# A change to a kernel

A Trainium2 kernel in Tile for eight cores. Each change is traced through the code before it is run; then its result is given, and at the end why.

## The inputs

From the reference program:

~~~python
kernel_name = 'mk_conv_seq_d2_conv_nchw256_8c8d96'
~~~

The reference program's inputs, by name, type and shape, before any split over the cores:

~~~text
x: bfloat16 [4, 256, 64, 64]
L0_conv_w1: bfloat16 [128, 256, 7, 7]
L0_conv_b1: bfloat16 [128]
L0_conv_w2: bfloat16 [49, 128, 1, 1]
L0_conv_b2: bfloat16 [49]
L1_conv_w1: bfloat16 [64, 256, 1, 1]
L1_conv_g1: bfloat16 [64]
L1_conv_b1: bfloat16 [64]
L1_conv_w2: bfloat16 [64, 64, 3, 3]
L1_conv_g2: bfloat16 [64]
L1_conv_b2: bfloat16 [64]
L1_conv_w3: bfloat16 [256, 64, 1, 1]
L1_conv_g3: bfloat16 [256]
L1_conv_b3: bfloat16 [256]
~~~

## The kernel

This version passes the check below.

~~~python
from contextlib import ExitStack
import ml_dtypes
import numpy as np
from concourse import bass, mybir
from concourse.kernels.custom_comms.operand import get_peer_info
from concourse.libnrt import ArmIdentity
BF = mybir.dt.bfloat16
F32 = mybir.dt.float32
ALU = mybir.AluOpType
ACT = mybir.ActivationFunctionType
ET = mybir.EngineType
AX = mybir.AxisListType
EPS = 1e-5
PAIRS = [((1, 1), (1, 2)), ((2, 1), (2, 2)), ((1, 3), (2, 3)), ((3, 1), (3, 2)), ((3, 3),)]
NT = {1: 4, 2: 4, 3: 3}
BOTH, TOP, BOT = 0, 1, 2
PHASE = {
    (0, 0): [(0, BOTH), (1, BOTH)],
    (0, 1): [(0, BOT), (1, BOT), (2, BOTH)],
    (1, 0): [(1, BOTH), (3, BOTH)],
    (1, 1): [(1, BOT), (2, BOT), (3, BOT), (4, BOTH)],
}
def input_shard_spec():
    return {
        "x": (("core_a", "core_b"), None, None, None),
    }
def _consts():
    bf = ml_dtypes.bfloat16
    ident = np.eye(128, dtype=np.float32)
    zsel = np.zeros((128, 8, 15, 32), np.float32)
    for u in range(7):
        for v in range(7):
            for s in range(8):
                for wi in range(32):
                    if (wi - s + 3) % 8 == v:
                        zsel[u * 7 + v, s, u + 4, wi] = 1
    mask = np.zeros((128, 2, 16), np.float32)
    for q in range(128):
        for fw in range(2):
            for wl in range(16):
                mask[q, fw, wl] = abs(q % 32 - (2 * wl + fw)) <= 3
    fold = np.zeros((128, 3, 49), np.float32)
    for k in range(49):
        fold[k, BOTH, k] = fold[64 + k, BOTH, k] = 1
        fold[k, TOP, k] = 1
        fold[64 + k, BOT, k] = 1
    cb = np.concatenate([ident, mask.reshape(128, 32), fold.reshape(128, 147)], 1).astype(bf)
    selp = np.zeros((128, 3), np.float32)
    for r in range(8):
        selp[2 * r, 0], selp[2 * r, 1], selp[2 * r + 1, 2] = 1 / 16, -1 / 16, 1 / 16
    sel3 = np.zeros((128, 6), np.float32)
    for r in range(8):
        for t in range(2):
            n = 1 / 16384 if t else 1 / 8
            sel3[8 * r + 2 * t, 3 * t], sel3[8 * r + 2 * t, 3 * t + 1] = n, -n
            sel3[8 * r + 2 * t + 1 : 8 * r + 2 + 5 * t, 3 * t + 2] = n
    cf = np.concatenate([selp, sel3], 1).astype(np.float32)
    hm = np.ones((2, 128, 2), np.float32)
    hm[0, 64:, 0] = 0
    hm[1, :64, 1] = 0
    return cb, cf, zsel[:49].reshape(49, -1).astype(bf), hm
def kernel(tc, ins, outs):
    nc = tc.nc
    out = outs[0]
    es = ExitStack()
    cb_np, cf_np, z_np, hm_np = _consts()
    cb_d = nc.inline_tensor(cb_np, name="cbf")
    cf_d = nc.inline_tensor(cf_np, name="cf32")
    z_d = nc.inline_tensor(z_np, name="zsel")
    hm_d = nc.inline_tensor(hm_np, name="hmask")
    by_logical = {ArmIdentity(k, n=128).logical: ArmIdentity(k, n=128) for k in range(128)}
    pid = nc.partition_id()
    half = pid % 2
    pp = es.enter_context(tc.sbuf_pool(name="persist", bufs=1))
    RN = [pp.tile([128, 3, 512 * n], BF, name=f"near{k}") for k, n in enumerate((1, 1, 2, 2, 2))]
    RF = [pp.tile([128, 4, 512], BF, name=f"far{k}") for k in range(8)]
    ev = [pp.tile([16 if i < 2 else 64, 128], F32, name=f"every{i}") for i in range(3)]
    stt = [pp.tile([128, 32], F32, name=f"stat{i}") for i in range(3)]
    W = pp.tile([128, 4, 2, 350], BF, name="W")
    WO = pp.tile([128, 3, 2, 500], BF, name="WO")
    EH = [pp.tile([128, 64], F32, name=f"eh{i}") for i in range(2)]
    cc = es.enter_context(
        tc.collective(
            replica_groups=[list(range(8))],
            shared_outs=[t[:] for t in (W, WO, *RN, *RF, *ev, *EH)],
            sems=21,
        )
    )
    sem_st, sem_halo, sem_n, sem_f = cc.sems[0:3], cc.sems[3], cc.sems[4:9], cc.sems[9:17]
    sem_w = cc.sems[17:21]
    cb = pp.tile([128, 128], BF, name="cb")
    cm = pp.tile([128, 32 + 147], BF, name="cm")
    cf = pp.tile([128, 9], F32, name="cf")
    zs = pp.tile([49, 8, 15, 32], BF, name="zs")
    hmask = pp.tile([128, 2], F32, name="hmask_t")
    ident = cb[:]
    mask = cm[:, 0:32].rearrange("p (a b) -> p a b", a=2)
    fold = cm[:, 32:179].rearrange("p (a b) -> p a b", a=3)
    selp, sel3 = cf[:, 0:3], cf[:, 3:9]
    xT = pp.tile([128, 4, 6, 256], BF, name="xT")
    w2T = pp.tile([128, 64], BF, name="w2T")
    w2Tp = pp.tile([128, 128], BF, name="w2Tp")
    bcol = pp.tile([128, 1], F32, name="bcol")
    w1cT = pp.tile([128, 2, 64], BF, name="w1cT")
    w3T = pp.tile([128, 256], BF, name="w3T")
    dgG = pp.tile([128, 2, 128], BF, name="dgG")
    w3dz = pp.tile([128, 2, 2, 128], BF, name="w3dz")
    w3z = pp.tile([128, 2, 256], BF, name="w3z")
    WB = pp.tile([128, 2, 3, 128], BF, name="WB")
    gb = pp.tile([128, 8], F32, name="gb")
    wp = es.enter_context(tc.sbuf_pool(name="wpool", bufs=2))
    dp = es.enter_context(tc.sbuf_pool(name="dpool", bufs=1))
    ps = es.enter_context(tc.psum_pool(name="ps", bufs=1))
    psB = es.enter_context(tc.psum_pool(name="psB", bufs=3))
    wide = []
    fixed = {}
    def bank(name, dt=F32):
        if name in fixed:
            return ps.tile([128, 512], dt, name=name, tag=fixed[name])
        if wide:
            wide.append(0)
            i = len(wide) % 5
            if i < 2:
                return ps.tile([128, 512 if dt == F32 else 1024], dt, name=name, tag=f"acc{i}")
        return psB.tile([128, 512 if dt == F32 else 1024], dt, name=name, tag="b")
    acc = {}
    wz = pp.tile([128, 512], BF, name="wz")
    epst = pp.tile([128, 1], F32, name="epst")
    def warm(n):
        b = bank("warm")
        for _ in range(n):
            nc.tensor.matmul(b[:], wz[:, 0:128], wz[:], start=True, stop=True)
    early_cm = tc.sbuf_pool(name="early", bufs=1)
    ep = early_cm.__enter__()
    xr = [ep.tile([128, 48, 64], BF, name=f"xr{m}") for m in range(2)]
    ras = [
        [
            RF[3 * m + a][:].rearrange("p a b -> p (a b)")[:, 0:1672].rearrange("p (i h w) -> p i h w", i=11, h=2)
            for a in range(3)
        ]
        for m in range(2)
    ]
    ms = tc.manual_schedule(engines={ET.PE, ET.DVE, ET.Activation, ET.SP, ET.Pool})
    ms.__enter__()
    for h in range(2):
        nc.vector.memset(xr[h][:, 0:8, :], 0.0)
        nc.vector.memset(xr[h][:, 40:48, :], 0.0)
    nc.gpsimd.memset(WB[:], 0.0)
    nc.gpsimd.memset(w3dz[:], 0.0)
    nc.gpsimd.memset(w3z[:], 0.0)
    for t in ras[0] + ras[1]:
        nc.gpsimd.memset(t[:, :, :, 0:6], 0.0)
        nc.gpsimd.memset(t[:, :, :, 70:76], 0.0)
    x = ins["x"]
    def block(slot):
        return slice(128 * slot, 128 * slot + 128)
    def load_x(m):
        nc.sync.dma_start(
            out=xr[m][:, bass.ds(8 - 6 * half, 38), :],
            in_=x[0, block(m), bass.ds(half * 26, 38), :],
        )
    w1d = ins["L0_conv_w1"]
    w1t = ep.tile([128, 32, 49], BF, name="w1raw")
    def load_w1():
        nc.sync.dma_start(
            out=w1t[:].rearrange("o (s c) t -> o s (c t)", s=2),
            in_=w1d.rearrange("o (s c) u v -> o s (c u v)", s=2)[:, :, bass.ds(pid * 784, 784)],
        )
    w2raw = ep.tile([49, 128], BF, name="w2raw")
    b1c = ep.tile([128, 1], BF, name="b1c")
    b2c = ep.tile([128, 1], BF, name="b2c")
    nc.vector.memset(wz[:], 0.0)
    nc.vector.memset(epst[:], EPS)
    for t in stt:
        nc.gpsimd.memset(t[:], 0.0)
    nc.vector.memset(w2T[:], 0.0)
    nc.vector.memset(w2Tp[:], 0.0)
    nc.vector.memset(b2c[:], 0.0)
    load_w1()
    nc.scalar.dma_start(out=cb[:], in_=cb_d[:, 0:128])
    nc.scalar.dma_start(out=w2raw[:], in_=ins["L0_conv_w2"].rearrange("k o a b -> k (o a b)"))
    load_x(0)
    w1c = ep.tile([64, 256], BF, name="w1c")
    nc.sync.dma_start(out=w1c[:], in_=ins["L1_conv_w1"].rearrange("o c a b -> o (c a b)"))
    w2c = ep.tile([64, 64, 9], BF, name="w2c")
    nc.sync.dma_start(
        out=w2c[:].rearrange("o i t -> o (i t)"), in_=ins["L1_conv_w2"].rearrange("o i a b -> o (i a b)")
    )
    w3c = ep.tile([128, 2, 64], BF, name="w3c")
    nc.sync.dma_start(out=w3c[:], in_=ins["L1_conv_w3"].rearrange("(m o) c a b -> o m (c a b)", m=2))
    nc.sync.dma_start(out=b1c[:], in_=ins["L0_conv_b1"].rearrange("(o a) -> o a", a=1))
    nc.sync.dma_start(out=b2c[64:113, :], in_=ins["L0_conv_b2"].rearrange("(o a) -> o a", a=1))
    load_x(1)
    nc.sync.dma_start(out=cm[:], in_=cb_d[:, 128:307])
    nc.sync.dma_start(out=cf[:], in_=cf_d[:, :])
    nc.sync.dma_start(out=hmask[:], in_=hm_d[bass.ds(half, 1), :, :].rearrange("a p c -> p (a c)"))
    gbr = ep.tile([128, 8], BF, name="gbr")
    for i, nm in enumerate(("g1", "b1", "g2", "b2")):
        for h in range(2):
            nc.sync.dma_start(
                out=gbr[h * 64 : h * 64 + 64, i : i + 1],
                in_=ins["L1_conv_" + nm].rearrange("(o a) -> o a", a=1),
            )
    for i, nm in enumerate(("g3", "b3")):
        for m in range(2):
            nc.sync.dma_start(
                out=gbr[:, 4 + 2 * i + m : 5 + 2 * i + m],
                in_=ins["L1_conv_" + nm][block(m)].rearrange("(o a) -> o a", a=1),
            )
    nc.sync.dma_start(out=zs[:].rearrange("p a b c -> p (a b c)"), in_=z_d[:, :])
    dummy = ep.tile([128, 1], F32, name="dummy")
    nc.scalar.copy(dummy[:], epst[:])
    warm(4)
    pw = bank("pw2", BF)
    nc.tensor.transpose(pw[:, 0:49], w2raw[:, :], ident[0:49, 0:49])
    nc.vector.tensor_copy(w2T[:, 0:49], pw[:, 0:49])
    nc.vector.tensor_copy(w2Tp[:, 64:113], pw[:, 0:49])
    warm(4)
    def make_bias():
        pb = bank("pbias")
        nc.tensor.matmul(pb[:, 0:1], w2Tp[:], b1c[:], start=True, stop=True)
        nc.vector.tensor_tensor(bcol[:], pb[:, 0:1], b2c[:], ALU.add)
    G = {}
    Ws = [ep.tile([128, w], BF, name=f"Ws{i}") for i, w in enumerate((350, 500))]
    EVEN, ODD = (0, 4, 2, 6), (1, 5, 3)
    pf = [ps.tile([128, 512], F32, name="pfuse", tag=t) for t in ("acc0", "acc3")]
    def fuse_sum(i, g, col, taps):
        for n, (u, v) in enumerate(taps):
            nc.tensor.matmul(
                pf[i][32 * g : 32 * g + 32, col : col + 50],
                w1t[:, :, 7 * u + v],
                w2T[:, 0:50],
                start=(n == 0),
                stop=(n == len(taps) - 1),
                skip_group_check=True,
            )
    def fuse(i):
        for g in range(4 - i):
            for v in range(7):
                fuse_sum(i, g, 50 * v, [((ODD if i else EVEN)[g], v)])
    def fuse_evac(i, g0, g1, eng):
        p = slice(32 * g0, 32 * g1)
        eng(Ws[i][p, 0:350], pf[i][p, 0:350])
    def fuse_pairs():
        sv = Ws[1][0:96, 0:350].rearrange("p (v k) -> p v k", k=50)
        nc.vector.tensor_tensor(
            Ws[1][0:96, 350:500].rearrange("p (v k) -> p v k", k=50), sv[:, 0:6:2], sv[:, 1:6:2], ALU.add
        )
    inc_w = {}
    SENDS = [(W[:, 0:2], 0, 0, 2), (W[:, 2:4], 0, 2, 4), (WO[:], 1, 0, 3)]
    def send_weights(k):
        to, i, g0, g1 = SENDS[k]
        inc_w[k] = cc.remote_dma_broadcast_einops(
            to.rearrange("p u s f -> p (u s) f"),
            Ws[i][32 * g0 : 32 * g1],
            remote_sem=sem_w[k],
            repeat="R (q c) f -> S (R c) q f",
            sizes=dict(q=2 * (g1 - g0)),
        )
    def wait_weights(k):
        cc.wait_inc(sem_w[k], inc_w[k], acquire=[SENDS[k][0]])
    GE = {}
    def fuse_sums(m, part):
        wv = W[:, :, m]
        add = nc.vector.tensor_tensor
        def fold2(dst, src):
            sv = src.rearrange("p u (v k) -> p u v k", k=50)
            add(dst.rearrange("p u (v k) -> p u v k", k=50), sv[:, :, 0:6:2], sv[:, :, 1:6:2], ALU.add)
        def pairsum(name, n, bufs=2):
            return wp.tile([128, n, 150], BF, name=name, bufs=bufs)
        if part == -1:
            ge = pairsum("GE", 4, 1)
            GE[m] = ge
            fold2(ge[:, 0:2], wv[:, 0:2])
        elif part == 0:
            ge = GE[m]
            fold2(ge[:, 2:4], wv[:, 2:4])
            xs = wp.tile([128, 2, 350], BF, name="XS")
            add(xs[:], wv[:, 0:2], wv[:, 2:4], ALU.add)
            gx = pairsum("GX", 2, 1)
            fold2(gx[:], xs[:])
            G[m, 1] = [(wv[:, 0], ge[:, 0]), (wv[:, 1], ge[:, 1])], [(wv[:, 2], ge[:, 2]), (wv[:, 3], ge[:, 3])], [
                (xs[:, 0], gx[:, 0]),
                (xs[:, 1], gx[:, 1]),
            ]
        elif part == 1:
            us = wp.tile([128, 3, 350], BF, name="US")
            add(us[:], wv[:, 0:3], WO[:, :, m, 0:350], ALU.add)
            gu = pairsum("GU", 3, 1)
            fold2(gu[:], us[:])
            lvl2(m, 2, 2, (1,))
            zs_ = wp.tile([128, 2, 350], BF, name="ZS")
            add(zs_[:, 0], us[:, 0], us[:, 2], ALU.add)
            add(zs_[:, 1], us[:, 1], wv[:, 3], ALU.add)
            gz = pairsum("GZ", 2, 1)
            fold2(gz[:], zs_[:])
            G[m, 2] = [(us[:, 0], gu[:, 0]), (us[:, 1], gu[:, 1])], [(us[:, 2], gu[:, 2]), G[m, 1][1][1]], [
                (zs_[:, 0], gz[:, 0]),
                (zs_[:, 1], gz[:, 1]),
            ]
        else:
            wo = [(WO[:, i, m, 0:350], WO[:, i, m, 350:500]) for i in range(3)]
            x3 = wp.tile([128, 500], BF, name="X3")
            add(x3[:], WO[:, 0, m], WO[:, 2, m], ALU.add)
            G[m, 3] = [wo[0], wo[1]], [wo[2]], [(x3[:, 0:350], x3[:, 350:500]), wo[1]]
    def weight(m, a, b, psi, n, mv):
        if psi >= 3:
            psi, n = ((0, 0), (1, 0), (0, 1))[n]
        row, g = G[m, a][psi][n]
        if b == 2:
            src, j = (row, 6) if mv == 3 else (g, mv)
        else:
            src, j = row, 2 * mv + (b == 3)
        w = 64 if 50 * j + 64 <= src.shape[-1] else 50
        return src[:, 50 * j : 50 * j + w]
    D = {}
    OB = {1: 6, 2: 6, 3: 5}
    def blocks(t, a):
        ob = OB[a]
        return t[:, 0 : 11 if a < 3 else 10], t[:, 0:5], t[:, 1 : ob], t[:, ob : ob + 5]
    def dtag(m, a, b):
        if 3 not in (a, b):
            return f"D{a}{b}"
        if a == 3 and b < 3:
            return f"D{1 + m}{b}"
        return f"D{min(a, 2) if b == 3 and a < 3 else a}3_{m}"
    def rows(m, a):
        xm = xr[m][:, 2:46].rearrange("p (i f) w -> p i f w", f=4)
        t = ras[m][a - 1]
        for par in range(2):
            o = par * OB[a]
            n = 5 if par or a == 3 else 6
            dst = t[:, o : o + n, :, 6:70]
            lo = slice(par, par + 2 * n - 1, 2)
            hi = slice(par + 1, par + 2 * n, 2)
            if a == 1:
                nc.vector.tensor_tensor(dst, xm[:, lo, 0:2, :], xm[:, lo, 2:4, :], ALU.subtract)
            elif a == 2:
                nc.scalar.copy(dst, xm[:, lo, 2:4, :])
            else:
                nc.vector.tensor_tensor(dst, xm[:, hi, 0:2, :], xm[:, lo, 2:4, :], ALU.subtract)
    def cols(m, a, b, eng=None):
        eng = eng or nc.vector
        d = dp.tile([128, 11, 4, 19], BF, name=f"D{a}{b}", tag=dtag(m, a, b) + ("x" if (m, a, b) == (1, 2, 1) else ""))
        n = 11 if a < 3 else 10
        src = ras[m][a - 1][:, 0:n].rearrange("p i h w -> p (i h) w").rearrange("p g (j f) -> p g f j", f=4)
        dst = d[:, 0:n].rearrange("p i (h w) j -> p (i h) w j", h=2)
        def tap(off, cnt=19):
            return src[:, :, off % 4 : off % 4 + 2, off // 4 : off // 4 + cnt]
        if b == 1:
            eng.tensor_tensor(dst, tap(0), tap(2), ALU.subtract)
        else:
            eng.memset(d[:, :, :, 18:19], 0.0)
            eng.tensor_tensor(dst[:, :, :, 0:18], tap(4, 18), tap(2, 18), ALU.subtract)
        D[m, a, b] = d
    def lvl2(m, a, b, which=(0, 1), eng=None):
        eng = eng or nc.vector
        src = ras[m][a - 1] if b == 2 else D[m, a, b][:]
        v = src.rearrange("p i c j -> p i (c j)")
        ob = OB[a]
        n3 = ob - 1
        w = 152 if b == 2 else 76
        for psi in which:
            n = n3 if psi else 5
            d = dp.tile([128, 5, w], BF, name=f"E{a}{b}{psi}", tag=f"E{psi}" + dtag(m, a, b))
            eng.tensor_tensor(d[:, 0:n], v[:, psi : psi + n], v[:, ob : ob + n], ALU.subtract)
            D[m, a, b, psi] = d
    def moving(m, a, b, psi, n, mv):
        if psi >= 2:
            src = ras[m][a - 1] if b == 2 else D[m, a, b][:]
            v = src.rearrange("p i c j -> p i (c j)")
            if psi == 2:
                n += OB[a]
            else:
                i = psi - 3 + n
                n = i // 2 + i % 2 * OB[a]
        else:
            v = D[m, a, b, psi]
        v = v[:, n : n + 4]
        if b == 2:
            return v.rearrange("p i (h j f) -> p (i h) f j", h=2, f=4)[:, :, 2:4, mv : mv + 16]
        return v.rearrange("p i (c j) -> p i c j", c=4)[:, :, :, mv : mv + 16]
    def make_xT(m, cs=range(4)):
        xv = xr[m].rearrange("p (r h) (w f) -> p h f r w", h=2, f=2)
        for c in cs:
            if (m, c) in ((0, 3), (1, 0), (1, 1)):
                b = ps.tile([128, 1024], BF, name="pxT", tag=f"acc{2 + m + c - 3 * (1 - m)}")
            else:
                b = bank("pxT", BF)
            for k in range(6):
                for q in range(4):
                    nc.tensor.transpose(
                        b[32 * q : 32 * q + 32, k * 128 : k * 128 + 128], xv[:, c // 2, c % 2, 4 * k + q, :], ident
                    )
            dst = xT[:, c, :, m * 128 : m * 128 + 128]
            src = b[:, 0:768].rearrange("p (k c) -> p k c", k=6)
            nc.scalar.copy(dst, src)
    TAG13 = ("acc0", "acc2", "acc3", "acc0", "acc2")
    SLOT2 = (("a", 0), ("a", 1), ("b", 0), ("c", 0))
    TAG2 = {"a": "acc1", "b": "acc4", "c": "acc1"}
    acc2 = {}
    NH = {1: (2, 2, 2), 2: (2, 2, 2), 3: (2, 1, 2)}
    def accv(k, h, b, psi):
        if psi == 2:
            g, half2 = SLOT2[k]
            v = acc2[g][h * 64 : h * 64 + 64, 256 * half2 : 256 * half2 + 256]
        else:
            v = acc[k][h * 64 : h * 64 + 64, :].rearrange("p (k s x) -> p k s x", k=4, s=2)[:, :, psi % 3]
            if b == 2:
                return v.rearrange("p k (h f j) -> p k h f j", h=2, f=2)
            return v.rearrange("p k (c j) -> p k c j", c=4)
        if b == 2:
            return v.rearrange("p (g f j) -> p g f j", f=2, j=16)
        return v.rearrange("p (k c j) -> p k c j", c=4, j=16)
    started = set()
    def conv(m, k, lo=0, hi=None):
        if k not in acc:
            acc[k] = ps.tile([128, 512], F32, name=f"acc{k}", tag=TAG13[k])
            if k < 4 and SLOT2[k][0] not in acc2:
                g = SLOT2[k][0]
                acc2[g] = ps.tile([128, 512], F32, name=f"accP{k}", tag=TAG2[g])
        taps = [
            [(p, psi, n, mv) for psi in range(3) for n in range(NH[p[0]][psi]) for mv in range(NT[p[1]])]
            for p in PAIRS[k]
        ]
        if len(taps) == 2:
            seq = [(h, *t) for both in zip(*taps) for h, t in enumerate(both)]
        else:
            seq = [
                (i % 2, (3, 3), 3 + so, mu, mv)
                for i, (so, mu, mv) in enumerate((so, mu, mv) for so in range(2) for mu in range(3) for mv in range(3))
            ]
        for i, (h, (a, b), psi, n, mv) in enumerate(seq):
            if not lo <= i < (len(seq) if hi is None else hi):
                continue
            key = (h, SLOT2[k][0] if psi == 2 else k)
            dst = accv(k, h, b, psi)
            mov = moving(m, a, b, psi, n, mv)
            if b == 2 and psi != 2:
                mov = mov.rearrange("p (k h) f j -> p k h f j", h=2)
            wt = weight(m, a, b, psi, n, mv)
            nc.tensor.matmul(
                dst[0 : wt.shape[-1]],
                wt,
                mov,
                start=key not in started,
                stop=m == 1,
                skip_group_check=True,
            )
            started.add(key)
    w3d = pp.tile([128, 2, 2, 64], BF, name="w3d")
    w2d = pp.tile([64, 9, 2, 64], BF, name="w2d")
    def prep():
        for h in range(2):
            nc.scalar.copy(w3d[:, :, h, :], w3c[:])
        for h in range(2):
            nc.scalar.copy(w2d[:, :, h, :], w2c[:].rearrange("o i t -> o t i"))
        pw1 = bank("pw1c", BF)
        for m in range(2):
            nc.tensor.transpose(
                pw1[:, m * 64 : m * 64 + 64], w1c[:, m * 128 : m * 128 + 128], ident[0:64, 0:64]
            )
        nc.scalar.copy(w1cT[:].rearrange("p m o -> p (m o)"), pw1[:, 0:128])
    PW = []
    def prep2():
        pw2 = ps.tile([128, 1024], BF, name="pw2c", tag="acc2")
        pw3 = ps.tile([128, 1024], BF, name="pw3c", tag="acc4")
        for m in range(2):
            nc.tensor.transpose(
                pw3[:, m * 128 : m * 128 + 128], w3d[:, m].rearrange("o h c -> o (h c)"), ident
            )
        for t in range(9):
            nc.tensor.transpose(
                pw2[:, t * 64 : t * 64 + 64], w2d[:, t].rearrange("o h i -> o (h i)"), ident[0:64, 0:64]
            )
        nc.scalar.copy(w3T[:], pw3[:, 0:256])
        PW.append(pw2)
    def prep2b():
        tv = PW[0][:, 0:576].rearrange("p (y x o) -> p y x o", y=3, x=3)
        for lo, bl, col, y in ((0, 0, 0, 1), (0, 0, 64, 0), (0, 1, 64, 2), (64, 0, 0, 0), (64, 1, 0, 2), (64, 1, 64, 1)):
            hp = slice(lo, lo + 64)
            nc.vector.tensor_copy(WB[hp, bl, :, col : col + 64], tv[hp, y])
    P = {}
    def evacP(k):
        p = RN[k][:, 2, :] if k < 2 else lp.tile([128, 512], BF, name=f"P{k}")[:]
        if k == 4:
            nc.scalar.copy(p, acc[k][:])
            P[k] = p
            return
        p2 = dp.tile([128, 256], F32, name="pair2", bufs=2)
        g, half2 = SLOT2[k]
        src = acc2[g][:, 256 * half2 : 256 * half2 + 256]
        if k == 1:
            nc.scalar.activation(p2[:], src, ACT.Identity, bias=bcol[:])
        else:
            nc.scalar.copy(p2[:], src)
        nc.vector.tensor_tensor(
            p.rearrange("p (k s x) -> p k s x", k=4, s=2),
            acc[k][:].rearrange("p (k s x) -> p k s x", k=4, s=2),
            p2[:].rearrange("p (k x) -> p k x", k=4).unsqueeze(2).to_broadcast([128, 4, 2, 64]),
            ALU.add,
        )
        P[k] = p
    fuse(0)
    fuse_evac(0, 0, 2, nc.scalar.copy)
    fuse_evac(0, 2, 4, nc.vector.tensor_copy)
    send_weights(0)
    send_weights(1)
    fuse(1)
    fuse_evac(1, 0, 3, nc.scalar.copy)
    rows(0, 1)
    fuse_pairs()
    send_weights(2)
    rows(0, 2)
    cols(0, 2, 1, nc.gpsimd)
    lvl2(0, 2, 2, (0,), nc.gpsimd)
    cols(0, 1, 1)
    lvl2(0, 1, 1, (0,))
    lvl2(0, 1, 2, (0,))
    lvl2(0, 1, 1, (1,))
    make_xT(0)
    make_xT(1)
    wait_weights(0)
    fuse_sums(0, -1)
    lvl2(0, 1, 2, (1,))
    wait_weights(1)
    fuse_sums(0, 0)
    conv(0, 0)
    lvl2(0, 2, 1, eng=nc.gpsimd)
    rows(1, 1)
    lvl2(1, 1, 2, (0,), nc.gpsimd)
    wait_weights(2)
    fuse_sums(0, 1)
    rows(1, 2)
    prep()
    make_bias()
    conv(0, 1)
    cols(1, 1, 1)
    lvl2(1, 1, 2, (1,), nc.gpsimd)
    cols(1, 2, 1, nc.gpsimd)
    lvl2(1, 1, 1)
    lvl2(1, 2, 2, (0,), nc.gpsimd)
    cols(0, 1, 3, nc.gpsimd)
    fuse_sums(1, -1)
    fuse_sums(1, 0)
    conv(1, 0)
    fuse_sums(0, 2)
    cols(0, 2, 3)
    lvl2(1, 2, 1)
    fuse_sums(1, 1)
    cols(1, 1, 3, nc.gpsimd)
    conv(1, 1)
    cols(1, 2, 3)
    lvl2(0, 1, 3)
    lvl2(0, 2, 3)
    fuse_sums(1, 2)
    rows(0, 3)
    evacP(0)
    evacP(1)
    lvl2(1, 1, 3)
    lvl2(1, 2, 3)
    rows(1, 3)
    for h in range(2):
        nc.scalar.copy(w3dz[:, :, h, 64 * h : 64 * h + 64], w3c[:])
    nc.scalar.copy(gb[:], gbr[:])
    early_cm.__exit__(None, None, None)
    lp = es.enter_context(tc.sbuf_pool(name="late", bufs=1, reuse_waits="tile"))
    spare = [RF[6][:, 0:2], RF[6][:, 2:4], RF[7][:, 0:2], RF[7][:, 2:4], RN[0][:, 0:2], RN[1][:, 0:2]]
    spare = [
        t.rearrange("p a b -> p (a b)").rearrange("p (r t c w) -> p r t c w", r=2, t=4, c=4) for t in spare
    ]
    A = [spare[0:3], spare[3:6]]
    Y = lp.tile([128, 2, 32, 64], BF, name="Y")
    S = lp.tile([128, 17, 66], BF, name="S")
    AT = {}
    SM = {}
    def phaseL(fh, fw):
        L = bank("L")
        lst = PHASE[fh, fw]
        for t in range(4):
            for i, (k, f) in enumerate(lst):
                nc.tensor.matmul(
                    L[:, t * 49 : t * 49 + 49],
                    P[k][:, t * 128 : t * 128 + 128],
                    fold[:, f],
                    start=(t == 0 and i == 0),
                    stop=(i == len(lst) - 1),
                    skip_group_check=True,
                )
        Lv = L[:, 0:196].rearrange("p (t k) -> p t k", t=4)
        mx = lp.tile([128, 4], F32, name="mx", bufs=2)
        nc.vector.tensor_reduce(mx[:], Lv, axis=AX.X, op=ALU.max, negate=True)
        e = lp.tile([128, 4, 49], F32, name="e", bufs=2)
        sm = lp.tile([128, 4], F32, name="sm", bufs=2)
        for t in range(4):
            nc.scalar.activation(
                e[:, t], Lv[:, t], ACT.Exp, bias=mx[:, t : t + 1], accum_out=sm[:, t : t + 1]
            )
        SM[fh, fw] = (e, sm)
    def phaseN(fh, fw):
        e, sm = SM[fh, fw]
        nc.vector.reciprocal(sm[:], sm[:])
        at = lp.tile([128, 4, 49], BF, name="at", bufs=3)
        nc.vector.tensor_tensor(at[:], e[:], sm[:].unsqueeze(2).to_broadcast([128, 4, 49]), ALU.mult)
        AT[fh, fw] = at
    def phaseT(fh, fw):
        at = AT[fh, fw]
        pt = bank("pat", BF)
        for t in range(4):
            nc.tensor.transpose(pt[0:49, t * 128 : t * 128 + 128], at[:, t, :], ident)
        aT = lp.tile([49, 8, 4, 16], BF, name="aT", bufs=2)
        nc.scalar.copy(aT[:].rearrange("p a b c -> p (a b c)"), pt[0:49, 0:512])
        AT[fh, fw] = aT
    def phaseG(fh, fw, bs=(1, 0, 2)):
        aT = AT[fh, fw]
        for b in bs:
            rhs_ok = [rh for rh in range(2) if (2 * rh + fh, b) not in ((0, 2), (3, 0))]
            G = bank("G")
            Gv = G[:].rearrange("p (r t c j s) -> p r t c j s", r=2, t=4, c=4, j=4)
            av = aT[:].rearrange("p (t r) c (j s) -> p r t c s j", r=2, s=4)
            for rh in rhs_ok:
                r = 2 * rh + fh
                for s4 in range(4):
                    s = 2 * s4 + fw
                    ri = 4 * (b - 1) - r + 7
                    nc.tensor.matmul(
                        Gv[:, rh, :, :, :, s4],
                        zs[0:49, s, ri : ri + 4, :].rearrange("p a b -> p (a b)"),
                        av[:, rh, :, :, s4, :],
                        start=True,
                        stop=True,
                        skip_group_check=True,
                    )
            r0, r1 = rhs_ok[0], rhs_ok[-1] + 1
            n = (r1 - r0) * 16
            nc.vector.tensor_tensor(
                A[fh][b][:, r0:r1].rearrange("p r t c (w f) -> p f (r t c) w", f=2)[:, fw],
                G[:, r0 * 256 : r1 * 256].rearrange("p (g w) -> p g w", w=16),
                mask[:, fw].unsqueeze(1).to_broadcast([128, n, 16]),
                ALU.mult,
            )
    def conv1(dst, hp, row, i0, n, p0, first):
        for m in range(2):
            nc.tensor.matmul(
                dst[hp * 64 : hp * 64 + 64, p0 * 64 : (p0 + n) * 64],
                w1cT[:, m, :],
                Y[:, m].rearrange("p (i f) w -> p i f w", f=4)[:, i0 : i0 + n, row, :],
                start=(m == 0 and first),
                stop=(m == 1),
                skip_group_check=True,
            )
    npy = [0]
    def involute(fh, parts=((0, 0, 0), (1, 0, 1), (0, 1, 0), (1, 1, 1))):
        for m, tp, on_act in parts:
            if True:
                b = ps.tile([128, 512], F32, name="py", tag=("acc4", "acc2", "acc3")[npy[0] % 3])
                npy[0] += 1
                bv = b[:].rearrange("p (t r h w f) -> p t h f r w", t=2, r=2, h=2, f=2)
                first = True
                for db in (1, 0, 2):
                    for t2 in range(2):
                        t = tp * 2 + t2
                        for c in range(4):
                            rs = slice(0, 2)
                            if (fh, db) == (0, 2):
                                rs = slice(1, 2)
                            if (fh, db) == (1, 0):
                                rs = slice(0, 1)
                            nc.tensor.matmul(
                                bv[:, t2, c // 2, c % 2, rs, :],
                                xT[:, c, t + db, m * 128 : m * 128 + 128],
                                A[fh][db][:, rs, t, c, :],
                                start=first,
                                stop=(db == 2),
                                skip_group_check=True,
                            )
                            first = False
                dst = Y[:, m].rearrange("p (g f) w -> p g (f w)", f=4)[
                    :, 4 * tp : 4 * tp + 4, 128 * fh : 128 * fh + 128
                ]
                src = b[:].rearrange("p (g w) -> p g w", g=4)
                if on_act == 2:
                    nc.scalar.copy(dst[:, 0:2], src[:, 0:2])
                    nc.vector.tensor_copy(dst[:, 2:4], src[:, 2:4])
                elif not on_act:
                    nc.vector.tensor_copy(dst, src)
                else:
                    nc.scalar.copy(dst, src)
    cols(0, 3, 1, nc.gpsimd)
    cols(1, 3, 1, nc.gpsimd)
    cols(0, 3, 3, nc.gpsimd)
    cols(1, 3, 3, nc.gpsimd)
    for m in range(2):
        nc.gpsimd.tensor_scalar(dgG[:, m], ident, gb[:, 4 + m : 5 + m], None, ALU.mult)
    nc.gpsimd.memset(S[:, :, 0:1], 0.0)
    nc.gpsimd.memset(S[:, :, 65:66], 0.0)
    conv(0, 2, 0, 24)
    conv(0, 2, 24)
    phaseL(0, 0)
    lvl2(0, 3, 2)
    lvl2(0, 3, 1)
    phaseN(0, 0)
    conv(1, 2)
    evacP(2)
    lvl2(1, 3, 2)
    lvl2(1, 3, 1)
    conv(0, 3, 0, 16)
    phaseT(0, 0)
    conv(0, 3, 16, 30)
    phaseL(0, 1)
    conv(0, 3, 30)
    phaseG(0, 0, (1,))
    conv(1, 3, 0, 12)
    phaseN(0, 1)
    phaseG(0, 0, (0,))
    conv(1, 3, 12, 24)
    phaseG(0, 0, (2,))
    conv(1, 3, 24)
    evacP(3)
    phaseT(0, 1)
    conv(0, 4)
    phaseL(1, 0)
    conv(1, 4, 0, 6)
    phaseG(0, 1, (1,))
    phaseN(1, 0)
    conv(1, 4, 6)
    evacP(4)
    wide.append(0)
    phaseG(0, 1, (0, 2))
    phaseT(1, 0)
    phaseL(1, 1)
    involute(0, ((0, 0, 1),))
    phaseN(1, 1)
    phaseG(1, 0, (1, 0))
    involute(0, ((1, 0, 1),))
    phaseG(1, 0, (2,))
    phaseT(1, 1)
    involute(0, ((0, 1, 1),))
    phaseG(1, 1, (1, 0, 2))
    involute(0, ((1, 1, 1),))
    wide.clear()
    involute(1, ((0, 0, 0), (1, 0, 1), (0, 1, 0), (1, 1, 1)))
    HX = [ps.tile([128, 512], F32, name="HX0", tag="acc0"), psB.tile([128, 512], F32, name="HX1", tag="b")]
    HZ = [ps.tile([128, 512], F32, name="HZ0", tag="acc1"), psB.tile([128, 512], F32, name="HZ1", tag="b")]
    fixed.update(warm="acc3", pg0="acc4")
    conv1(HZ[0], 0, 0, 1, 4, 0, True)
    conv1(HX[0], 1, 1, 0, 4, 0, True)
    bs0 = lp.tile([128, 4, 6], F32, name="bs0")
    conv1(HX[0], 0, 2, 0, 4, 0, True)
    conv1(HZ[0], 1, 3, 0, 4, 0, True)
    conv1(HZ[1], 0, 0, 5, 3, 0, True)
    conv1(HZ[1], 0, 0, 0, 1, 3, False)
    conv1(HX[1], 1, 1, 4, 4, 0, True)
    nc.vector.bn_stats(bs0[:, 0], HX[0][:, 0:256])
    nc.vector.bn_stats(bs0[:, 1], HZ[0][:, 0:256])
    conv1(HX[1], 0, 2, 4, 4, 0, True)
    conv1(HZ[1], 1, 3, 4, 4, 0, True)
    edge = lp.tile([128, 64], F32, name="edge")
    nc.vector.bn_stats(bs0[:, 2], HX[1][:, 0:256])
    nc.scalar.copy(edge[:], HZ[1][:, 192:256])
    prep2()
    nc.vector.bn_stats(bs0[:, 3], HZ[1][:, 0:256])
    ms.__exit__(None, None, None)
    pe_only = es.enter_context(ExitStack())
    pe_only.enter_context(tc.manual_schedule(engines={ET.PE, ET.DVE, ET.Activation}))
    def small(n, cols, name):
        return lp.tile([n, cols], F32, name=name)
    def stats_exchange(i, j):
        rows = small(128, 32, f"rows{i}")
        nc.vector.transpose(rows[:], stt[i][:])
        return cc.remote_dma_broadcast_einops(
            ev[i][:],
            rows[0 :: 32 // j],
            remote_sem=sem_st[i],
            repeat="R (q j) f -> S (R j) (q f)",
            sizes=dict(q=4, j=j),
        )
    def bn_finish(i, bs, step=16):
        st = stt[i]
        nc.vector.bn_aggr(st[:, 0 : 2 * step : step], bs[:].rearrange("p a b -> p (a b)"))
        mean, var = st[:, 0:1], st[:, step : step + 1]
        nc.vector.scalar_tensor_tensor(var, mean, mean, var, ALU.mult, ALU.add)
    def bn_affine(i):
        pg = bank(f"pg{i}")
        nc.tensor.matmul(pg[:, 0:3], ev[i][:], selp[0:16, :], start=True, stop=False, skip_group_check=True)
        for h in range(2):
            nc.tensor.matmul(
                pg[64 * h : 64 * h + 64, 0:3],
                ev[i][:, 64 - 64 * h : 128 - 64 * h],
                selp[0:16, :],
                start=False,
                stop=True,
                skip_group_check=True,
            )
        v = small(128, 1, f"v{i}")
        sc = small(128, 1, f"sc{i}")
        bi = small(128, 1, f"bi{i}")
        nc.vector.tensor_scalar(v[:], pg[:, 1:2], pg[:, 0:1], pg[:, 2:3], ALU.mult, ALU.add)
        nc.scalar.activation(v[:], v[:], ACT.Abs_reciprocal_sqrt, bias=epst[:])
        nmg = small(128, 1, f"nmg{i}")
        nc.vector.tensor_tensor(nmg[:], pg[:, 1:2], gb[:, 2 * i : 2 * i + 1], ALU.mult)
        nc.vector.scalar_tensor_tensor(bi[:], nmg[:], v[:], gb[:, 2 * i + 1 : 2 * i + 2], ALU.mult, ALU.add)
        nc.vector.tensor_tensor(sc[:], v[:], gb[:, 2 * i : 2 * i + 1], ALU.mult)
        return sc, bi
    for arm in tc.SwitchCoreId([ET.Pool], n=128):
        peer = by_logical[arm.logical ^ 1]
        info = get_peer_info(arm.pa, peer.pa)
        for n in range(2):
            hp = slice(64 * n, 64 * n + 64)
            cc.remote_dma(
                EH[1 - n][hp],
                edge[hp],
                remote_sem=sem_halo,
                pid=info.peer_pid,
                routing_id=info.peer_routing_id,
                dma_engine_mask=info.peer_dma_mask,
            )
    for n in range(2):
        hp = slice(64 * n, 64 * n + 64)
        nc.gpsimd.tensor_copy(EH[n][hp], edge[hp])
    bn_finish(0, bs0)
    inc0 = stats_exchange(0, 2)
    prep2b()
    warm(7)
    for h in range(2):
        nc.gpsimd.tensor_copy(w3z[64 * h : 64 * h + 64, h, :], w3T[64 * h : 64 * h + 64, :])
    cc.wait_inc(sem_st[0], inc0, acquire=[ev[0][:]])
    cc.wait_inc(sem_halo, 32, acquire=[e[:] for e in EH])
    sc, bi = bn_affine(0)
    warm(4)
    xv = [t[:, 0:256].rearrange("p (i w) -> p i w", i=4) for t in HX]
    zv = [t[:, 0:256].rearrange("p (i w) -> p i w", i=4) for t in HZ]
    def act_aff(dst, src):
        nc.scalar.activation(dst, src, ACT.Relu, bias=bi[:], scale=sc[:])
    rows_of = {
        "odd0": (S[:, 5:8:2, 1:65], xv[0][:, 2:4]),
        "even0": (S[:, 4:9:2, 1:65], zv[0][:, 1:4]),
        "odd1": (S[:, 9:16:2, 1:65], xv[1]),
        "even1": (S[:, 10:15:2, 1:65], zv[1][:, 0:3]),
        "top": (S[:, 1:4:2, 1:65], xv[0][:, 0:2]),
        "two": (S[:, 2:3, 1:65], zv[0][:, 0:1]),
    }
    def aff(g):
        nc.vector.tensor_scalar(*rows_of[g], sc[:], bi[:], ALU.mult, ALU.add)
    def clip(g):
        nc.vector.tensor_scalar(rows_of[g][0], rows_of[g][0], 0.0, None, ALU.max)
    def edge_row(n, eng, step):
        row = S[:, 16 * n, 1:65]
        if step == 0:
            eng.tensor_scalar(row, EH[n][:], sc[:], bi[:], ALU.mult, ALU.add)
        else:
            eng.tensor_scalar(row, row, 0.0, hmask[:, n : n + 1], ALU.max, ALU.mult)
    edge_row(1, nc.gpsimd, 0)
    edge_row(1, nc.gpsimd, 1)
    for g in ("even0", "odd1", "even1"):
        act_aff(*rows_of[g])
    aff("odd0")
    edge_row(0, nc.vector, 0)
    clip("odd0")
    aff("top")
    edge_row(0, nc.vector, 1)
    aff("two")
    clip("top")
    clip("two")
    fixed.clear()
    C2 = {}
    for n in (1, 2, 3, 0):
        c2 = ps.tile([128, 512], F32, name=f"C2_{n}", tag=f"acc{(0, 2, 3, 4)[n]}")
        C2[n] = c2[:, 0:256]
        for i in range(6):
            bl, dx = i // 3, i % 3
            nc.tensor.matmul(
                C2[n],
                WB[:, bl, dx, :],
                S[:, 4 * n + bl : 4 * n + bl + 4, dx : dx + 64],
                start=(i == 0),
                stop=(i == 5),
            )
    warm(4)
    bs1 = lp.tile([128, 4, 6], F32, name="bs1")
    for j in (1, 2, 3, 0):
        nc.vector.bn_stats(bs1[:, j], C2[j])
    bn_finish(1, bs1)
    inc1 = stats_exchange(1, 2)
    warm(4)
    cc.wait_inc(sem_st[1], inc1, acquire=[ev[1][:]])
    sc, bi = bn_affine(1)
    warm(6)
    hs = small(128, 4, "hs")
    H2 = [lp.tile([128, 256], BF, name=f"H2_{q}") for q in range(4)]
    tmp = {q: lp.tile([128, 256], BF, name=f"h2tmp{q}") for q in (3, 0)}
    for q in (1, 2):
        nc.scalar.activation(H2[q][:], C2[q], ACT.Relu, bias=bi[:], scale=sc[:], accum_out=hs[:, q : q + 1])
    for q in (3, 0):
        nc.vector.tensor_scalar(tmp[q][:], C2[q], sc[:], bi[:], ALU.mult, ALU.add)
    for q in (3, 0):
        nc.vector.tensor_scalar(H2[q][:], tmp[q][:], 0.0, 0.0, ALU.max, ALU.add, accum_out=hs[:, q : q + 1])
    cnt = [0]
    slots = [("acc1", ps), ("b", psB), ("b", psB), ("b", psB), ("acc2", ps), ("acc3", ps), ("acc4", ps), ("acc0", ps)]
    def conv3(m, q, tag=None):
        tg, pool = slots[cnt[0] % 8]
        cnt[0] += 1
        t = pool.tile([128, 512], F32, name="c3", tag=tg)
        for par in range(2):
            nc.tensor.matmul(
                t[:].rearrange("p (j r w) -> p r j w", r=2, w=64)[:, par],
                w3z[:, par, m * 128 : m * 128 + 128],
                H2[q][:],
                start=(par == 0),
                stop=True,
                skip_group_check=True,
            )
        return t
    bs3 = lp.tile([128, 4, 6], F32, name="bs3")
    st3 = stt[2][:, 0:32:4]
    hsb = lp.tile([128, 2, 4], BF, name="hsb")
    nc.gpsimd.tensor_copy(hsb[:, 0], hs[:])
    nc.gpsimd.tensor_tensor(hsb[:, 1], hs[:], hsb[:, 0], ALU.subtract)
    for n, q in enumerate((1, 2, 3, 0)):
        t = conv3(0, q)
        nc.vector.bn_stats(bs3[:, q], t[:])
        t = conv3(1, q)
        junk = lp.tile([128, 512], BF, name="junk", bufs=2)
        nc.scalar.activation(junk[:], t[:], ACT.Square, accum_out=st3[:, 3 + q : 4 + q])
    pm = bank("pm")
    for i in range(8):
        nc.tensor.matmul(
            pm[:, 0:1], w3T[:, 128:256], hsb[:, i // 4, i % 4 : i % 4 + 1], start=(i == 0), stop=(i == 7)
        )
    warm(2)
    nc.scalar.copy(st3[:, 2:3], pm[:, 0:1])
    bn_finish(2, bs3, 4)
    FT = {}
    def preload(k):
        m, q = k // 4, k % 4
        FT[k] = (
            ps.tile([128, 512], F32, name=f"FT{k}", tag=f"acc{k}")
            if k < 5
            else psB.tile([128, 512], F32, name=f"FT{k}", tag="b")
        )
        nc.tensor.matmul(
            FT[k][:],
            ident,
            Y[:, m, 8 * q : 8 * q + 8, :].rearrange("p h w -> p (h w)"),
            start=True,
            stop=False,
            skip_group_check=True,
        )
    pe_only.close()
    fs = es.enter_context(ExitStack())
    fs.enter_context(tc.manual_schedule(engines={ET.PE, ET.DVE, ET.Activation}))
    def c3mm(k, lhs=None, first=False):
        lhs = w3s[k // 4][:] if lhs is None else lhs
        for par in range(2):
            nc.tensor.matmul(
                FT[k][:].rearrange("p (j r w) -> p r j w", r=2, w=64)[:, par],
                lhs[:, par],
                H2[k % 4][:],
                start=(first and par == 0),
                stop=True,
                skip_group_check=True,
            )
    FT[0] = ps.tile([128, 512], F32, name="FT0", tag="acc0")
    c3mm(0, w3z[:, :, 0:128], True)
    preload(1)
    inc2 = stats_exchange(2, 8)
    for k in range(2, 5):
        preload(k)
    warm(1)
    cc.wait_inc(sem_st[2], inc2, acquire=[ev[2][:]])
    pg = bank("pg3")
    nc.tensor.matmul(pg[:, 0:6], ev[2][:], sel3[0:64, :], start=True, stop=True)
    warm(4)
    sc3 = small(128, 2, "sc3")
    bi3 = small(128, 2, "bi3")
    v3 = small(128, 2, "v3")
    dg = lp.tile([128, 2, 128], BF, name="dg")
    w3s = [lp.tile([128, 2, 128], BF, name=f"w3s{m}") for m in range(2)]
    NG = [(0, 1), (1, 1), (2, 2), (4, 2), (6, 2)]
    FG = [lp.tile([128, 512 * n], BF, name=f"F{k}") for k, n in NG]
    F = [FG[0], FG[1]] + [FG[2 + i // 2][:, 512 * (i % 2) : 512 * (i % 2) + 512] for i in range(6)]
    pw3s = bank("pw3s")
    def w3scale_a(m):
        for par in range(2):
            nc.tensor.matmul(
                pw3s[:, par * 128 : par * 128 + 128],
                w3dz[:, m, par],
                dg[:, m],
                start=True,
                stop=True,
                skip_group_check=True,
            )
    def w3scale_b(m):
        nc.scalar.copy(w3s[m][:].rearrange("p a b -> p (a b)"), pw3s[:, 0:256])
    def make_sc(m):
        c = slice(m, m + 1)
        nc.vector.tensor_tensor(sc3[:, c], v3[:, c], gb[:, 4 + m : 5 + m], ALU.mult)
    def make_bi(m):
        c = slice(m, m + 1)
        nc.vector.scalar_tensor_tensor(bi3[:, c], nmg3[:, c], v3[:, c], gb[:, 6 + m : 7 + m], ALU.mult, ALU.add)
    def relu(k, on_act):
        m = k // 4
        if on_act:
            nc.scalar.activation(F[k][:], FT[k][:], ACT.Relu, bias=bi3[:, m : m + 1])
        else:
            nc.vector.tensor_scalar(F[k][:], FT[k][:], bi3[:, m : m + 1], 0.0, ALU.add, ALU.max)
    def make_v(m):
        g = [pg[:, 3 * m + i : 3 * m + i + 1] for i in range(3)]
        nc.vector.tensor_scalar(v3[:, m : m + 1], g[1], g[0], g[2], ALU.mult, ALU.add)
    def make_rs(m):
        nc.scalar.activation(v3[:, m : m + 1], v3[:, m : m + 1], ACT.Abs_reciprocal_sqrt, bias=epst[:])
    ftmp = lp.tile([128, 256], F32, name="ftmp")
    nmg3 = small(128, 2, "nmg3")
    def make_nmg(m):
        nc.vector.tensor_tensor(nmg3[:, m : m + 1], pg[:, 3 * m + 1 : 3 * m + 2], gb[:, 4 + m : 5 + m], ALU.mult)
    make_v(0)
    make_rs(0)
    make_v(1)
    make_nmg(0)
    make_nmg(1)
    make_sc(0)
    make_bi(0)
    def f0(h):
        c = slice(256 * h, 256 * h + 256)
        nc.vector.scalar_tensor_tensor(
            ftmp[:], FT[0][:, c], sc3[:, 0:1], Y[:, 0, 4 * h : 4 * h + 4, :].rearrange("p h w -> p (h w)"), ALU.mult, ALU.add
        )
        nc.vector.tensor_scalar(F[0][:, c], ftmp[:], bi3[:, 0:1], 0.0, ALU.add, ALU.max)
    nc.scalar.activation(dg[:, 0], dgG[:, 0], ACT.Identity, scale=v3[:, 0:1])
    f0(0)
    w3scale_a(0)
    make_rs(1)
    nc.vector.tensor_scalar(dg[:, 1], dgG[:, 1], v3[:, 1:2], None, ALU.mult)
    w3scale_b(0)
    f0(1)
    c3mm(1)
    w3scale_a(1)
    c3mm(2)
    relu(1, True)
    w3scale_b(1)
    relu(2, False)
    make_bi(1)
    c3mm(3)
    relu(3, True)
    preload(5)
    preload(6)
    c3mm(4)
    relu(4, False)
    c3mm(5)
    relu(5, True)
    preload(7)
    c3mm(6)
    relu(6, False)
    c3mm(7)
    relu(7, True)
    fs.close()
    NEAR, FAR = (1, 5, 4), (2, 6, 3, 7)
    parts = [[(0, 256), (256, 512)]] + [[(0, 512)]] * 7
    def dst(r, k, n, b=1):
        m, q = k // 4, k % 4
        c = m
        h = 32 * (r % 2) + 8 * q
        o = out[r // 2 : r // 2 + 2 * b - 1 : 2, 128 * c : 128 * c + 128, h : h + 8 * n, :]
        return o.rearrange("b c h w -> c b (h w)")
    for arm in tc.SwitchCoreId([ET.Pool, ET.SP], n=128):
        r = arm.logical % 8
        if r == 0:
            def engines(ranks):
                return sum(
                    bin(get_peer_info(by_logical[arm.logical + i].pa, arm.pa).peer_dma_mask).count("1")
                    for i in ranks
                )
            def near(g):
                k, n = NG[g]
                cc.wait_inc(sem_n[g], engines(NEAR) * sum(len(parts[i]) for i in range(k, k + n)), acquire=[RN[g][:]])
                nc.sync.dma_start(out=dst(1, k, n, 2), in_=RN[g][:, 0:2, :])
                nc.sync.dma_start(out=dst(4, k, n), in_=RN[g][:, 2:3, :])
            def far(k):
                cc.wait_inc(sem_f[k], engines(FAR) * len(parts[k]), acquire=[RF[k][:]])
                nc.sync.dma_start(out=dst(2, k, 1, 2), in_=RF[k][:, 0:2, :])
                nc.sync.dma_start(out=dst(3, k, 1, 2), in_=RF[k][:, 2:4, :])
            for lo, hi in parts[0]:
                nc.sync.dma_start(
                    out=out[0, 0:128, lo // 64 : hi // 64, :].rearrange("c h w -> c (h w)"), in_=F[0][:, lo:hi]
                )
            for k in range(1, 6):
                nc.sync.dma_start(out=dst(0, k, 1), in_=F[k][:, 0:512].unsqueeze(1))
            nc.sync.dma_start(out=dst(0, 6, 2), in_=FG[4][:].unsqueeze(1))
            for k in range(5):
                near(k)
                far(k)
            for k in range(5, 8):
                far(k)
        else:
            peer = by_logical[arm.logical - r]
            info = get_peer_info(arm.pa, peer.pa)
            for k in range(8):
                if r in NEAR:
                    g = max(i for i in range(5) if NG[i][0] <= k)
                    o = 512 * (k - NG[g][0])
                    to, sem = RN[g][:, NEAR.index(r), o : o + 512], sem_n[g]
                else:
                    to, sem = RF[k][:, FAR.index(r), :], sem_f[k]
                for lo, hi in parts[k]:
                    cc.remote_dma(
                        to[:, lo:hi],
                        F[k][:, lo:hi],
                        remote_sem=sem,
                        pid=info.peer_pid,
                        routing_id=info.peer_routing_id,
                        dma_engine_mask=info.peer_dma_mask,
                    )
    es.close()
~~~

## The check

Each version is built for the chip and then run in the instruction-level simulator with its race detector on. The run must end, and the outputs must be finite and agree with the reference within bounds. A version can fail by a data race, a semaphore race, a deadlock, NaN or inf, wrong values, a read of memory that it has not written, or a refusal by the build. The simulator fills memory that was never written with NaN and refuses most reads of bytes that still belong to an earlier tile. Tile gives a tile its slot at its first write; tiles of one tag take their slots in the order in which the code first writes them, while other ready work may be reordered; a deadlock over slots is found when the kernel is built. The race detector takes semaphore waits and drains, with what follows from them, as order. Queue order serves between TensorE's matmuls and transposes, except in the row-tile case below; on another engine it does not order a compute instruction's write after an earlier compute instruction's read, whatever the distance. It also counts as data races, when nothing orders them, two engines on one PSUM bank and 32-partition quadrant, reads included; two matmuls from different row tiles of one tiling mode into one bank and quadrant; and two Pool instructions in which different Q7 cores both read or both write the same 16 partitions, the cores being counted from each operand's start partition. A wait on an engine's compute instruction covers its earlier compute instructions. Most reads of SBUF or PSUM bytes last written under another tensor's name are refused, padding included.

## Change 1, to the kernel above

~~~diff
--- before.py
+++ after.py
@@ -260,6 +260,7 @@
     def wait_weights(k):
         cc.wait_inc(sem_w[k], inc_w[k], acquire=[SENDS[k][0]])
     GE = {}
+    UG = {}
     def fuse_sums(m, part):
         wv = W[:, :, m]
         add = nc.vector.tensor_tensor
@@ -283,11 +284,14 @@
                 (xs[:, 0], gx[:, 0]),
                 (xs[:, 1], gx[:, 1]),
             ]
-        elif part == 1:
+        elif part == 0.5:
             us = wp.tile([128, 3, 350], BF, name="US")
             add(us[:], wv[:, 0:3], WO[:, :, m, 0:350], ALU.add)
             gu = pairsum("GU", 3, 1)
             fold2(gu[:], us[:])
+            UG[m] = (us, gu)
+        elif part == 1:
+            us, gu = UG[m]
             lvl2(m, 2, 2, (1,))
             zs_ = wp.tile([128, 2, 350], BF, name="ZS")
             add(zs_[:, 0], us[:, 0], us[:, 2], ALU.add)
@@ -530,6 +534,7 @@
     rows(1, 1)
     lvl2(1, 1, 2, (0,), nc.gpsimd)
     wait_weights(2)
+    fuse_sums(0, 0.5)
     fuse_sums(0, 1)
     rows(1, 2)
     prep()
@@ -544,12 +549,13 @@
     fuse_sums(1, -1)
     fuse_sums(1, 0)
     conv(1, 0)
+    fuse_sums(1, 0.5)
     fuse_sums(0, 2)
-    cols(0, 2, 3)
     lvl2(1, 2, 1)
     fuse_sums(1, 1)
     cols(1, 1, 3, nc.gpsimd)
     conv(1, 1)
+    cols(0, 2, 3)
     cols(1, 2, 3)
     lvl2(0, 1, 3)
     lvl2(0, 2, 3)
@@ -559,7 +565,6 @@
     evacP(1)
     lvl2(1, 1, 3)
     lvl2(1, 2, 3)
-    rows(1, 3)
     for h in range(2):
         nc.scalar.copy(w3dz[:, :, h, 64 * h : 64 * h + 64], w3c[:])
     nc.scalar.copy(gb[:], gbr[:])
@@ -699,6 +704,7 @@
     phaseL(0, 0)
     lvl2(0, 3, 2)
     lvl2(0, 3, 1)
+    rows(1, 3)
     phaseN(0, 0)
     conv(1, 2)
     evacP(2)
~~~

### Trace

1. Hunks in order.
 - A dict `UG = {}` is added.
 - `fuse_sums` part 1 is split. Part 0.5 makes `US` (tag bufs=2) and `GU` (bufs=1); part 1 reads them through `UG[m]`.
 - `fuse_sums(0, 0.5)` is called directly before `fuse_sums(0, 1)`.
 - `fuse_sums(1, 0.5)` comes after `conv(1, 0)`, and `cols(0, 2, 3)` (tag D23_0) moves below `conv(1, 1)`.
 - `rows(1, 3)` is removed before `early_cm.__exit__` and added after `lvl2(0, 3, 1)`. It reads `xr[1]` and writes `ras[1][2]`, a view of `RF[5]`.

2. Split of part 1. Does every path create `UG[m]` before part 1 reads it? For m=0 the two calls are adjacent; for m=1, 0.5 is called, then `fuse_sums(0, 2)`, `lvl2(1, 2, 1)`, then part 1. The `0.5` test stands before `part == 1` and the `else`, so no call falls into the wrong branch. `WO` is read by `add(us[:], wv[:, 0:3], WO[:, :, m, 0:350], ALU.add)`; for both m this follows `wait_weights(2)`. Shapes are unchanged.

3. `GU` has one slot. Does writing m=1 early overwrite pair sums that m=0 still needs, or make a slot cycle? `G[0, 2]` pair sums are taken only when `b == 2`. For a=2 that is pair (2,2), in `conv(0, 1)`, which is issued before `conv(1, 0)`. Pair (2,3) in `conv(0, 2)` takes `src, j = row, ...`, which is not a pair sum, and `US` has two slots, one per m. The DVE write waits for matmuls of `conv(0, 1)`. Their inputs (among them `lvl2(0, 2, 1)`, `cols(0, 2, 1)`, `fuse_sums(0, 1)`) are all issued earlier, so nothing waits on the later DVE work. No cycle here.

4. `cols(0, 2, 3)` moved. Its source is `ras[0][1]` = `RF[1]`, written by `rows(0, 2)`. The first reader of its result is `lvl2(0, 2, 3)`, two lines after the new place (`cols(1, 2, 3)` and `lvl2(0, 1, 3)` stand between). `dtag(0, 2, 3)` gives "D23_0", and m=1 gives "D23_1", so no slot is shared with `cols(1, 2, 3)`. `conv(1, 1)` uses only (2,1) and (2,2). The move closes.

5. `rows(1, 3)` moved. Who reads `RF[5]` in between? Its body is made by `dst = t[:, o : o + n, :, 6:70]`: for a=3, `OB[3]` = 5, so par 0 writes i = 0..4 and par 1 writes i = 5..9. The only earlier writes are `nc.gpsimd.memset(t[:, :, :, 0:6], 0.0)` and `nc.gpsimd.memset(t[:, :, :, 70:76], 0.0)`, the margins. The remote data for `RF[5]` arrives only at the kernel's end, on core 0.
 After the definition of `involute` stand `cols(0, 3, 1, nc.gpsimd)`, `cols(1, 3, 1, nc.gpsimd)`, `cols(0, 3, 3, nc.gpsimd)`, `cols(1, 3, 3, nc.gpsimd)`. All four still precede `conv(0, 2, 0, 24)`, hence also the new `rows(1, 3)`.

6. Run `cols(1, 3, 1)` by hand. Here n = 10, `src` covers `ras[1][2]` i = 0..9, both h, 76 columns, and `eng.tensor_tensor(dst, tap(0), tap(2), ALU.subtract)` runs. `tap(0)` takes columns 4j and 4j+1. For j=0 these are 0 and 1, margin, written. For j=2 they are 8 and 9, in 6:70, unwritten. For a middle j=9 they are 36 and 37, unwritten; for j=18, 72 and 73, margin. `tap(2)` at j=1 takes 6 and 7, unwritten. So most elements of the operand have no writer.
 Could scheduling put `rows(1, 3)` first? It is on DVE, the reader on Pool. Tile derives dependencies from code order: the later write becomes a write-after-read that waits for `cols`, not a producer. Both engines are in `manual_schedule`. The read therefore comes before the write on every schedule.

7. Consequence further on. `D[1, 3, 1]` and `D[1, 3, 3]` carry the NaN filling into `lvl2(1, 3, 1)`, `conv(1, 3)` and `conv(1, 4)`, then the softmax. The read comes before any NaN in the products.

8. Second place: `xr[1]` lives in `ep`, closed by `early_cm.__exit__(None, None, None)`. `rows(1, 3)` now reads it afterwards, while `lp` tiles (`Y`, `S`, `mx`, `e`) are given space and `S` and `mx` are written before that line. If one covers `xr[1]`, the read meets another tile's bytes, or the release order closes a cycle. How the builder treats an access after a pool closes is not printed, and neither is the layout. `rows(0, 3)` remains before the exit and is sound.

9. Weighing: the unwritten `RF[5]` body is certain and needs no knowledge of the layout. The `xr[1]` read after its pool's close is of the same kind, with a build refusal or a deadlock as the alternative. NaN on the way would be the same fault seen later. The forecast is failure by a read of memory not written.

Verdict before the run: it reads memory that it has not written, or goes out of bounds (chance of passing: 2 in 100).

### Result

The version deadlocked.

~~~text
concourse.bass_interp.DeadlockException: Deadlock detected!
Core 0, ins I-846, BassTilePoolBoundary (release boundary of pool early) from kernel.py::571 deadlocked waiting for instruction I-929, InstTensorTensor from kernel.py::345 to complete in instruction I-846
Core 0, ins I-846, BassTilePoolBoundary (release boundary of pool early) from kernel.py::571 deadlocked waiting for instruction I-930, InstTensorTensor from kernel.py::345 to complete in instruction I-846
Core 0, ins I-846, BassTilePoolBoundary (release boundary of pool early) from kernel.py::571 deadlocked waiting for instruction I-3914, BassTileRelease from test.py::544 to start in instruction I-846
Core 0, ins I-847, BassTilePoolBoundary (alloc boundary of pool late) from kernel.py::572 deadlocked waiting for instruction I-846, BassTilePoolBoundary (release boundary of pool early) from kernel.py::571 to start in instruction I-847
Core 0, ins I-864, InstMemset from kernel.py::700 deadlocked waiting for instruction I-847, BassTilePoolBoundary (alloc boundary of pool late) from kernel.py::572 to complete in instruction I-864
Core 0, ins I-865, InstMemset from kernel.py::701 deadlocked waiting for instruction I-847, BassTilePoolBoundary (alloc boundary of pool late) from kernel.py::572 to complete in instruction I-865
Core 0, ins I-865, InstMemset from kernel.py::701 deadlocked waiting for instruction I-864, InstMemset from kernel.py::700 to start in instruction I-865
Core 0, ins I-914, InstTensorReduce from kernel.py::597 deadlocked waiting for instruction I-847, BassTilePoolBoundary (alloc boundary of pool late) from kernel.py::572 to complete in instruction I-914
Core 0, ins I-917, InstActivation from kernel.py::
~~~

## Trying a fix

Steps 5, 6 and 8 hold the fault. I-846 waits for I-929 and I-930, `rows(1, 3)`; late-pool alloc I-847 waits for I-846, and I-914, `mx`'s reduce, earlier on Vector, waits for I-847. The repair puts `rows(1, 3)` before both `early_cm.__exit__` and `cols(1, 3, 1, nc.gpsimd)`; the message is cut.

~~~diff
--- before.py
+++ after.py
@@ -566,4 +566,5 @@
     lvl2(1, 1, 3)
     lvl2(1, 2, 3)
+    rows(1, 3)
     for h in range(2):
         nc.scalar.copy(w3dz[:, :, h, 64 * h : 64 * h + 64], w3c[:])
@@ -705,5 +706,4 @@
     lvl2(0, 3, 2)
     lvl2(0, 3, 1)
-    rows(1, 3)
     phaseN(0, 0)
     conv(1, 2)
~~~

Both subtractions now precede the pool's close and the Pool reads of `RF[5]`, so the release cycle and the unwritten read both go. The rest of the change stays: the early `US` and `GU` and the later `cols(0, 2, 3)`. The one risk is the single `GU` slot, which waits for `conv(0, 1)`; its inputs all stand earlier, so no cycle is expected. No space is added. Chance of passing: 95 in 100.

The patched version passed the check.

The run confirms that the cycle is gone with `rows(1, 3)` before the exit; the patched version was not run on a chip. The patch cures the fault and gives up one part of the change, the later place of `rows(1, 3)`. "Steps 5, 6 and 8 hold the fault" is too wide: steps 5 and 6 describe a separate unwritten read of `RF[5]`, which no run showed. The message bears out only the cycle of step 8.

## Why change 1 failed

The deciding rule shows in the message: the release boundary of a pool waits for every access to its tiles, also for one that comes later in the code, and the alloc boundary of `late` waits for that release. The edge that closes the cycle is DVE's order, which the code supplies: `phaseL(0, 0)` precedes the moved `rows(1, 3)`, and DVE is in `tc.manual_schedule(engines=...)`. Before the change, `rows(1, 3)` stood above `early_cm.__exit__(None, None, None)`, and that place protected it.

On a chip. The build stops while the instructions are being ordered, so no program exists and nothing reaches a chip.

The trace in hindsight. Step 8 reached the right place and named "the release order closes a cycle", then kept it only as an alternative because the builder's treatment was "not printed". It also made the cycle depend on a `late` tile covering `xr[1]`; in the message the wait is between the two pools' boundaries, and no overlap of tiles is named.

Printed code was enough to suspect the cycle: `early_cm.__exit__` precedes `lp`, and a DVE write to a tile of `lp` comes before the late `rows(1, 3)`. What the code alone does not settle is that `late` has to wait for the release of `early`.

Step 9 ranked the `RF[5]` read first. It judged a run-time read, while the order is settled while the program is still being built. It also called the `xr[1]` read "of the same kind", but `xr[1]` is written by its memsets and by `load_x(1)`; what is wrong there is the access after the pool's exit, not missing data. The unwritten read of steps 5 and 6 follows from the text but was not run. The patched version does not have it: `rows(1, 3)` precedes `cols(1, 3, 1, nc.gpsimd)` there.

Step 4 miscounts: `lvl2(0, 2, 3)` comes three lines after the moved `cols(0, 2, 3)`, with two lines between.

To carry over. When a call moves past a pool's exit, list every tile it reads or writes and which pool owns it; if the closed pool owns one, check whether the call must come after an instruction that needs a pool waiting for that release, be it by the order of a manually ordered engine, as here, or by a chain of dependencies. Such a cycle is met before any data fault.
